# A change to a kernel

A Trainium2 kernel in raw Bass. Each change is traced through the code before it is run; then its result is given, and at the end why.

## The inputs

The reference program's inputs, by name, type and shape:

~~~text
x: float32 [16, 64, 256]
ctx_2048: float32 [16, 64, 256]
mask_BxS2_bk0: bool [16, 64]
g_xattn: float32 [2]
g_ffn: float32 [2]
L0_xattn_w: float32 [256]
L0_xattn_u: float32 [256]
L0_ffn_w_gate_up: float32 [2048, 256]
L0_ffn_w_proj: float32 [256, 1024]
L1_ffn_weight: float32 [256, 256]
L1_ffn_weight_scale: float32 []
L1_ffn_bias: float32 [256]
~~~

## The kernel

This version passes the check below. Parts that the changes do not touch are left out, as marked.

~~~python
from contextlib import ExitStack
import concourse.bass as bass
from concourse import mybir
from concourse.alu_op_type import AluOpType as ALU
ACT = mybir.ActivationFunctionType
AX_X = mybir.AxisListType.X
F32 = mybir.dt.float32
BF16 = mybir.dt.bfloat16
FP16 = mybir.dt.float16
U16 = mybir.dt.uint16
U32 = mybir.dt.uint32
U8 = mybir.dt.uint8
P = 128
LN_EPS = 1e-5
RMS_EPS = 2.0 ** -23
GROUP = 64
SCALE_MIN = 1e-8
WARM_FIRST = 9
WARM_SECOND = 4
WARM_THIRD = 8
WARM_FFN = 8
WARM_LAST = 6
WARM_BETWEEN = 3
BONUS_CAP = 60.0
FP8_MAX = 448.0
FP8_SCALE_MIN = 1e-7
FP8_LEAST_NORMAL = 2.0 ** -6
FP8_MAGIC = 1.5 * 2.0 ** 20
MASKED = 1e30
def gated_blocks(nc, x, ctx_in, mask, g_xattn, g_ffn, w_decay, u_bonus, w_gate_up, w_proj,
                 w_lin, w_lin_scale, b_lin, out):
    B, T, C = x.shape
    H = w_proj.shape[1]
    NTOK = B * T
    TILES = NTOK // P
    CHUNKS = 2
    TPC = TILES // CHUNKS
    CT = TPC * P
    BPC = B // CHUNKS
    CH = C // P
    HT = H // P
    RG = 4
    PAIRS = 6
    PARTS = [(0, TPC, 2), (TPC, 2, 7), (TPC + 2, 2, 6)]
    PART_UNITS = [(0, HT), (HT, HT // 2), (HT + HT // 2, HT // 2)]
    UNITS = 2 * HT
    XT_COUNT = (CH, CH + 1, CH + 2)
    XT_BANK = (3, 7)
    MIX_BANK = (2, 3, 4)
    MSQ_BANK = (2, 7, 4)
    GU_PAIRS = 4
    assert (C, T, H, CT) == (256, 64, 1024, 512)
    with ExitStack() as ctx:
        def sb(name, shape, dt=F32):
            return ctx.enter_context(nc.sbuf_tensor(name, shape, dt))
        def sem(name):
            return ctx.enter_context(nc.semaphore(name))
        ps = ctx.enter_context(nc.psum_tensor("ps", [P, 8, 512], F32))
        wgu_b = nc.dram_tensor("wgu_b", (2 * H, C), BF16)
        wp_b = nc.dram_tensor("wp_b", (C, H), BF16)
# ... lines 61 to 72 left out
        ident = sb("ident", [P, P])
# ... lines 74 to 127 left out
        E = sb("E", [P, TILES, P])
# ... lines 129 to 143 left out
        ET = wp_raw[:, 0, :]
# ... lines 145 to 155 left out
        wp_cast = sem("wp_cast")
# ... lines 157 to 183 left out
        G_ready = sem("G_ready")
# ... lines 185 to 189 left out
        y_ready = sem("y_ready")
# ... lines 191 to 200 left out
        wsum_ps = sem("wsum_ps")
        wsc_raw = sem("wsc_raw")
# ... lines 203 to 206 left out
        xlo_ready = sem("xlo_ready")
        gate_ps = sem("gate_ps")
        up_ps = sem("up_ps")
        sil_ready = sem("sil_ready")
        h_ready = sem("h_ready")
# ... lines 212 to 234 left out
        wl_f = sem("wl_f")
# ... lines 236 to 256 left out
        ROW_GROUPS = [0, 2, 1, 3]
        QUANT_ORDER = (0, 1, 4, 2, 3, 5)
        def gu_bank(n, up):
            return 4 + 2 * (n % 2) + up if n < HT else 4 + (2 * (n - HT) + up) % 3
        def part_of(n):
            return 0 if n < HT else 1 + (n - HT) // (HT // 2)
        def added(n):
            return n - HT - part_of(n) + 1
        def tiles_of(q):
            return slice(PARTS[q][0], PARTS[q][0] + PARTS[q][1])
        def cols_of(q):
            return slice(PARTS[q][0] * P, (PARTS[q][0] + PARTS[q][1]) * P)
        def by_half(a):
            return a.rearrange("p (c t) -> p c t", c=CH)
        def xqt_block(k):
            return by_half(xqt[:, k, :])
        def xqm_block(k):
            return by_half(xqm[:, k, :])
        def xq_block(k):
            return xq[:, :, 2 * k * P:2 * (k + 1) * P]
        block = ctx.enter_context(nc.Block())
        @block.sync
        def _(sp):
            for q in range(2):
                sp.dma_start(xs[:, 2 * q:2 * q + 2, :], x_t[:, 2 * q:2 * q + 2, :]).then_inc(in_x[q], 16)
            sp.dma_start(ctx_sb[:, 0:TPC, :], ctx_t[:, 0:TPC, :]).then_inc(in_ctx[0], 16)
            sp.dma_start(xs[:, TPC:TILES, :], x_t[:, TPC:TILES, :]).then_inc(in_x[2], 16)
            sp.dma_start(ctx_sb[:, TPC:TILES, :], ctx_t[:, TPC:TILES, :]).then_inc(in_ctx[1], 16)
            for p in range(GU_PAIRS):
                g = ROW_GROUPS[p]
                sp.wait_ge(wgu_cast[g], 16)
                for a in range(CH):
                    sp.dma_start(wT[:, p, a * 512:(a + 1) * 512], wgu_b[g * 512:(g + 1) * 512, a * P:(a + 1) * P],
                                 transpose=True).then_inc(in_wT[p], 16)
            sp.wait_ge(wp_cast, 16)
            for ht in range(HT):
                p, o = GU_PAIRS + ht // 4, (ht % 4) * C
                sp.dma_start(wT[:, p, o:o + C], wp_b[:, ht * P:(ht + 1) * P], transpose=True).then_inc(in_wT[p], 16)
            sp.dma_start(wlin_raw[:, :, :], wlin_t).then_inc(in_wlin, 16)
            for k in range(4):
# ... lines 297 to 300 left out
        def _(pool):
            own = [0]
            def link(ins):
                own[0] += 1
                ins.then_inc(own_p, 1)
                pool.wait_ge(own_p, own[0])
            pool.memset(ident[:, :], 0.0).then_inc(ident_0, 1)
            pool.wait_ge(ident_0, 1)
            pool.affine_select(out=ident[:, :], in_=ident[:, :], compare_op=ALU.not_equal, fill=1.0, base=0,
# ... lines 310 to 315 left out
            def cast_weights(g):
                pool.dma_start(wgu_b_rows[g], wgu_rows[g]).then_inc(wgu_cast[g], 16)
# ... lines 318 to 320 left out
            def power_and_shift(stage, first, n, count):
                tiles = slice(first, first + n)
                pool.wait_ge(mv_ready[stage], count)
                link(pool.tensor_scalar(ve[:, stage, tiles], mv[:, stage, tiles, 1], LN_EPS, 1.0, ALU.add, ALU.mult))
                link(pool.tensor_tensor(rstd[:, stage, tiles], ve[:, stage, tiles], minus_half[:, 0:n], ALU.pow))
                link(pool.tensor_scalar(nmean[:, tiles], mv[:, stage, tiles, 0], -1.0, 0.0, ALU.mult, ALU.add))
                pool.tensor_tensor(shift[:, tiles], nmean[:, tiles], rstd[:, stage, tiles],
                                   ALU.mult).then_inc(rstd_ready[stage], 1)
            def power(stage, first, n, count):
                tiles = slice(first, first + n)
                pool.wait_ge(mv_ready[stage], count)
                link(pool.tensor_scalar(ve[:, stage, tiles], mv[:, stage, tiles, 1], LN_EPS, 1.0, ALU.add, ALU.mult))
                pool.tensor_tensor(rstd[:, stage, tiles], ve[:, stage, tiles], minus_half[:, 0:n],
                                   ALU.pow).then_inc(rstd_ready[stage], 1)
            def add_bias(k, q):
                pool.wait_ge(xn_ready[3], q + 1)
                pool.tensor_tensor(res[:, 2 * k:2 * k + 2, :], res[:, 2 * k:2 * k + 2, :],
                                   bias_bc[:, :].unsqueeze(1).broadcast_to([P, 2, C]), ALU.add).then_inc(resb_ready, 1)
# ... lines 339 to 341 left out
            pool.memset(dec.rearrange("p c (b t) -> p c b t", t=T + 1)[:, :, :, 0:1], 0.0).then_inc(dec_0, 1)
            pool.wait_ge(dec_0, 2)
            pool.wait_ge(decay_exp, 1)
            for c in range(CH):
                pool.tensor_scalar(dec[:, c, :], dec[:, c, :], decay[:, c:c + 1], 0.0, ALU.mult,
                                   ALU.add).then_inc(dec_ready, 1)
            pool.memset(masked_bias[:, :], -MASKED).then_inc(edges_ready, 1)
            for g in ROW_GROUPS[2:]:
                cast_weights(g)
            power_and_shift(0, TPC, TPC, 2)
            pool.dma_start(wp_b[:, :], w_proj).then_inc(wp_cast, 16)
            pool.memset(ones_col[:, :], 1.0)
            pool.memset(E[:, :, :], 0.0).then_inc(edges_ready, 1)
            power_and_shift(1, 0, TPC, 1)
            pool.wait_ge(tg_ready, 1)
            pool.tensor_tensor(wls_tg[:, :], wls[:, :], tg[:, 3:4], ALU.mult).then_inc(wls_ready, 1)
            pool.wait_ge(in_bias, 16)
            pool.tensor_scalar(bg_row[:, :], b_row[:, :], tg[0:1, 3:4], 0.0, ALU.mult, ALU.add).then_inc(bias_ready, 1)
            def sum_squares(n):
                q = part_of(n)
                first = PART_UNITS[q][0]
                pool.wait_ge(sq_ready, n + 1)
                if n == first + 1:
                    pool.tensor_tensor(sqsum[:, q - 1, :], squares[first % 4], squares[n % 4], ALU.add).then_inc(sqsum_ready, 1)
                else:
                    pool.wait_ge(sqsum_ready, added(n - 1))
                    pool.tensor_tensor(sqsum[:, q - 1, :], sqsum[:, q - 1, :], squares[n % 4], ALU.add).then_inc(sqsum_ready, 1)
            def rms_power(q):
                pool.wait_ge(msq_ready, q + 1)
                pool.tensor_tensor(rinv[:, tiles_of(q)], msq[:, tiles_of(q)], minus_half[:, 0:PARTS[q][1]],
                                   ALU.pow).then_inc(rinv_ready, 1)
            def part_power(stage, q):
                power(stage, PARTS[q][0], PARTS[q][1], q + 1)
            part_power(1, 1)
            part_power(1, 2)
            rms_power(0)
            part_power(2, 0)
            for n in (HT + 1, HT + 2, HT + 3):
                sum_squares(n)
            rms_power(1)
            part_power(2, 1)
            sum_squares(HT + 5)
            part_power(3, 0)
            sum_squares(HT + 6)
            pool.wait_ge(bias_in, 1)
# ... lines 387 to 395 left out
        def _(act):
# ... lines 397 to 410 left out
            def front_value(h, c):
                act.wait_ge(vT_ready, CH * h + c + 1)
                act.activation(ctxT[:, c, h * CT:(h + 1) * CT], ps[:, 2 + c, :], ACT.Copy).then_inc(ctxT_ready, 1)
            def front_key(k):
                act.wait_ge(kT_ready, k + 1)
                act.activation(kv[:, k, 0, :, 1:T + 1], ps[:, k % CH, :].rearrange("p (b t) -> p b t", t=T),
                               ACT.Exp).then_inc(G_ready, 1)
            def invert(k):
                act.wait_ge(den_ready, k + 1)
                act.activation(den[:, k, :], den[:, k, :], ACT.Ln).then_inc(ln_den, 1)
                act.wait_ge(ln_den, k + 1)
                act.activation(den[:, k, :], den[:, k, :], ACT.Exp, scale=-1.0).then_inc(inv_ready, 1)
            def ln_apply(stage, first, n, count):
                act.wait_ge(rstd_ready[stage], count)
                for i in range(first, first + n):
                    ins = act.activation(xn[:, i, :], res[:, i, :], ACT.Identity, scale=rstd[:, stage, i:i + 1],
                                         bias=shift[:, i:i + 1])
                ins.then_inc(xn_ready_act, 1)
            def scales_in(p):
                act.wait_ge(wsum_ps, p + 1)
                bank = 4 + 2 * (p % 2)
                act.activation(wscale[:, p, :], ps[:, bank:bank + 2, :].rearrange("p a b -> p (a b)"), ACT.Copy,
                               scale=1.0 / GROUP).then_inc(wsc_raw, 1)
            def xn_high(g):
                act.wait_ge(xnT_ps, g + 1)
                if g < CH:
                    act.activation(xhi[:, 0, g, :], ps[:, 2 + g, :], ACT.Copy).then_inc(xhi_ready, 1)
                else:
                    o = (g - CH) * 2 * P
                    act.activation(xhi[:, 1, :, o:o + 2 * P], by_half(ps[:, XT_BANK[g - CH], :]), ACT.Copy).then_inc(xhi_ready, 1)
            def mask_in():
                act.wait_ge(edges_ready, 2)
                act.wait_ge(mask_ps_ready, 1)
                act.activation(mask_add.rearrange("p i m -> p (i m)"), mask_ps, ACT.Identity, scale=MASKED,
                               bias=masked_bias[:, 0:1]).then_inc(mask_ready, 1)
            front_value(0, 0)
            act.wait_ge(cols_ready, 2)
            act.activation(exp_out[:, :], exp_in[:, :], ACT.Exp).then_inc(decay_exp, 1)
            act.wait_ge(edges_ready, 1)
            front_key(0)
            front_value(0, 1)
            front_key(1)
            act.preload_act_table_set("natural_log_exp_and_others")
            mask_in()
            invert(0)
            front_value(1, 0)
            front_value(1, 1)
            scales_in(0)
            scales_in(1)
            invert(1)
            ln_apply(0, TPC, TPC, 2)
            front_key(CH)
            scales_in(2)
            front_key(CH + 1)
            act.preload_act_table_set("silu_and_others")
            ln_apply(1, 0, TPC, 1)
            scales_in(3)
            scales_in(4)
            xn_high(0)
            xn_high(1)
            scales_in(5)
            def silu(n):
                act.wait_ge(gate_ps, n + 1)
                if n >= 2:
                    act.wait_ge(h_ready, n - 1)
                act.activation(sil[:, n % 2, :], ps[:, gu_bank(n, 0), :], ACT.Silu).then_inc(sil_ready, 1)
            def square(n):
                act.wait_ge(h_ready, n + 1)
                if 4 <= n < HT + 3:
                    act.wait_ge(sq_used, n - 3)
                elif n == HT + 3:
                    act.wait_ge(msq_ps, 1)
                elif n >= HT + 4:
                    act.wait_ge(sqsum_ready, added(HT + 3))
                act.activation(squares[n % 4], hidden[n // HT][:, n % HT, :], ACT.Square).then_inc(sq_ready, 1)
            def project_weight(a):
                act.wait_ge(wq_ready, QUANT_ORDER.index(GU_PAIRS + a) + 1)
                act.activation(wpf[:, a, :], wT[:, GU_PAIRS + a, :], ACT.Copy).then_inc(wpf_ready, 1)
            def linear_weight():
                act.wait_ge(wlT_ps, 1)
                act.wait_ge(wls_ready, 1)
                act.activation(wl[:, :, :].rearrange("p c o -> p (c o)"), ps[:, 3, :], ACT.Copy, scale=wls_tg[:, 0:1])
                act.activation(wl_parts[:, 0, :, :].rearrange("p c o -> p (c o)"), ps[:, 3, :], ACT.Copy,
                               scale=wls_tg[:, 0:1]).then_inc(wl_f, 1)
            def bias_spread():
                act.wait_ge(bias_ps, 1)
                act.activation(bias_bc[:, :], ps[:, 0, 0:C], ACT.Copy).then_inc(bias_in, 1)
            def linear_middle():
                act.wait_ge(wl_rest, 1)
                act.activation(wl_parts[:, 1, :, :], wl_res[:, 0, :, :], ACT.Copy).then_inc(wl_mid, 1)
            def q_in(q):
                first, n, bank = PARTS[q]
                if q == 0:
                    for c in range(CH):
                        act.wait_ge(qT_ps, c + 1)
                        act.activation(qT[:, c, cols_of(q)], ps[:, bank + c, :], ACT.Copy).then_inc(qT_ready, 1)
                else:
                    act.wait_ge(qT_ps, XT_COUNT[q])
                    act.activation(qT[:, :, cols_of(q)], by_half(ps[:, bank, :]), ACT.Copy).then_inc(qT_ready, 1)
            def softmax_exp(q):
                act.wait_ge(scs_ready, q + 1)
                for s in range(2):
                    r = slice(64 * s, 64 * s + 64)
                    act.activation(E[r, tiles_of(q), 64 * s:64 * s + 64], scs[r, tiles_of(q), :], ACT.Exp).then_inc(E_ready, 1)
            def attn_in(q):
                first, n, bank = PARTS[q]
                act.wait_ge(ET_ps, q + 1)
                act.activation(ET[:, cols_of(q)], ps[:, bank + (q == 0), 0:n * P], ACT.Copy).then_inc(ET_ready, 1)
            def xn3_in(q):
                first, n, bank = PARTS[q]
                if q == 0:
                    for c in range(CH):
                        act.wait_ge(xn3T_ps, c + 1)
                        act.activation(xn3T[:, c, cols_of(q)], ps[:, bank + c, :], ACT.Copy).then_inc(xn3T_ready, 1)
                else:
                    act.wait_ge(xn3T_ps, XT_COUNT[q])
                    act.activation(xn3T[:, :, cols_of(q)], by_half(ps[:, bank, :]), ACT.Copy).then_inc(xn3T_ready, 1)
            for n in range(UNITS):
                silu(n)
                if n == 7:
                    project_weight(1)
                if n >= 1 and n not in (HT, HT + 4):
                    square(n - 1)
                if n == 1:
                    bias_spread()
                    linear_weight()
                if n == 2:
                    project_weight(0)
                if n in (3, 5):
                    act.preload_act_table_set("natural_log_exp_and_others")
                    invert(2 + n // 5)
                    act.preload_act_table_set("silu_and_others")
                if n == 7:
                    square(n)
                    xn_high(CH)
                    xn_high(CH + 1)
                if n == HT + 3:
                    q_in(0)
                    square(n)
                    act.preload_act_table_set("natural_log_exp_and_others")
                    softmax_exp(0)
                    act.preload_act_table_set("silu_and_others")
                if n == HT + 4:
                    attn_in(0)
# ... lines 555 to 576 left out
        def _(pe):
            def spread_rows():
                pe.wait_ge(in_w, 16)
                pe.wait_ge(in_rows, 64)
                for c in range(CH):
                    pe.matmul(ps[:, 6, 2 * c:2 * c + 2], wu_rows[0:2, c * P:(c + 1) * P], ident[0:2, 0:2], start=True, stop=True)
                pe.matmul(ps[:, 1, 4:9], ones_row[0:1, :], g_row[0:1, 0:5], start=True, stop=True).then_inc(cols_ps, 1)
            def spread_mask():
                pe.wait_ge(mask_row, 1)
                for half in range(2):
                    mm = pe.matmul(ps[64 * half:64 * half + 64, 7, :], ones_row_b[0:1, :], mb_row[0:1, :, half, :],
                                   start=True, stop=True)
                mm.then_inc(mask_ps_ready, 1)
            def front_values(h):
                pe.wait_ge(in_ctx[h], 16)
                for c in range(CH):
# ... lines 593 to 597 left out
                    t.then_inc(vT_ready, 1)
            def decay_row(h, c):
                if h == 0:
                    if c == 0:
                        pe.wait_ge(const_ready, 1)
                        pe.wait_ge(guard_row, 1)
                    if c == 1:
                        pe.wait_ge(tg_ready, 1)
                else:
                    pe.wait_ge(G_ready, CH * (h - 1) + c + 1)
                pe.matmul(ps[:, c, :], ngrow[0:1, c * P:(c + 1) * P], t_row[0:1, :],
                          start=True, stop=False, skip_group_check=True)
            def front_keys(h, c):
                if h == 0:
                    pe.wait_ge(xn_ready[0], 1)
                else:
                    pe.wait_ge(xn_ready_act, 1)
                for i in range(TPC):
                    mm = pe.matmul(ps[:, c, i * P:(i + 1) * P], xn[:, h * TPC + i, c * P:(c + 1) * P], ident[:, :],
                                   start=False, stop=(i == TPC - 1), skip_group_check=True)
                mm.then_inc(kT_ready, 1)
            def weight_sums(p):
                pe.wait_ge(wabs_ready, p + 1)
                bank = 4 + 2 * (p % 2)
                if p == 1:
                    pe.wait_ge(mask_ready, 1)
                    pe.wait_ge(cols_ready, 2)
                if p >= 2:
                    pe.wait_ge(wsc_raw, p - 1)
                for a in range(2):
                    mm = pe.matmul(ps[:, bank + a, :], group_ones[:, :], wabs[:, p, a * 512:(a + 1) * 512],
                                   start=True, stop=True)
                mm.then_inc(wsum_ps, 1)
            def spread_greatest():
                pe.wait_ge(amax_ready, 1)
                pe.transpose(ps[:, 4, 0:P], amax1[:, :].broadcast_to([P, P]), ident[:, :]).then_inc(aspread_ps, 1)
            def y_back(h):
                bank = 2 + h
                pe.wait_ge(y_ready, CH * (h + 1))
                if h == 0:
                    pe.wait_ge(ctxT_ready, CHUNKS * CH)
                else:
                    pe.wait_ge(wl_f, 1)
                    pe.wait_ge(sil_ready, HT - 1)
                for i in range(TPC):
                    for c in range(CH):
                        o = (i % 2) * C + c * P
                        t = pe.transpose(ps[:, bank + i // 2, o:o + P], y[:, CH * h + c, i * P:(i + 1) * P], ident[:, :])
                    if i % 2:
                        t.then_inc(yT_ready, 1)
            def first_half_xT():
                pe.wait_ge(res_ready[1], 1)
                pe.wait_ge(xn_ready_act, 2)
                for c in range(CH):
                    for i in range(TPC):
                        t = pe.transpose(ps[:, 2 + c, i * P:(i + 1) * P], xn[:, i, c * P:(c + 1) * P], ident[:, :])
                    t.then_inc(xnT_ps, 1)
            def second_half_xT(g):
                pe.wait_ge(res_ready[1], 2 + g)
                pe.wait_ge(xn_ready[1], 1 + g)
                if g == 0:
                    pe.wait_ge(wl_f, 1)
                else:
                    pe.wait_ge(h_ready, HT)
                for c in range(CH):
                    for i in range(2):
                        o = c * 2 * P + i * P
                        t = pe.transpose(ps[:, XT_BANK[g], o:o + P], xn[:, TPC + 2 * g + i, c * P:(c + 1) * P], ident[:, :])
                t.then_inc(xnT_ps, 1)
            def part_T(stage, q, ready):
                first, n, bank = PARTS[q]
                if stage == 2:
                    pe.wait_ge(xn_ready[2], q + 1)
                    if q == 0:
                        pe.wait_ge(xlo_ready, CH + 2)
                        pe.wait_ge(msq_ready, 1)
                    elif q == 1:
                        pe.wait_ge(msq_ready, 2)
                    else:
                        pe.wait_ge(h_ready, UNITS)
                else:
                    pe.wait_ge(res_ready[3], q + 1)
                    if q == 0:
                        pe.wait_ge(xn_ready[3], 1)
                    else:
                        pe.wait_ge(xn_ready[3], q + 1)
                for c in range(CH):
                    for i in range(n):
                        b, o = (bank + c, i * P) if q == 0 else (bank, c * 2 * P + i * P)
                        t = pe.transpose(ps[:, b, o:o + P], xn[:, first + i, c * P:(c + 1) * P], ident[:, :])
                    if q == 0 or c == CH - 1:
                        t.then_inc(ready, 1)
            def gate_up(n):
                j = n % HT
                if n < HT:
                    pe.wait_ge(wq_ready, 2 if j < 4 else 5)
                if n == 0:
                    pe.wait_ge(xlo_ready, CH)
                if n == 1:
                    pe.wait_ge(wsc_raw, PAIRS)
                if n >= HT and n == PART_UNITS[part_of(n)][0]:
                    pe.wait_ge(xlo_ready, CH + part_of(n))
                for up in range(2):
                    bank = gu_bank(n, up)
                    if n >= HT:
                        if up:
                            pe.wait_ge(sil_ready, n)
                        else:
                            pe.wait_ge(h_ready, n - 1)
                    elif n >= 2:
                        if up:
                            pe.wait_ge(h_ready, n - 1)
                        else:
                            pe.wait_ge(sil_ready, n - 1)
                    if n < HT:
                        blocks = [(j, 0, slice(0, CT), 0)]
                    else:
                        o = (part_of(n) - 1) * 2 * P
                        m = 2 * ((n - HT) % (HT // 2))
                        blocks = [(m, 0, slice(o, o + 2 * P), 1), (m + 1, 2 * P, slice(o, o + 2 * P), 1)]
                    for jj, d, cols, h in blocks:
                        p = 2 * (jj // 4) + up
                        out = ps[:, bank, d:d + cols.stop - cols.start]
                        for c in range(CH):
                            w = wT[:, p, c * 512 + (jj % 4) * P:c * 512 + (jj % 4 + 1) * P]
                            pe.matmul(out, w, xhi[:, h, c, cols], start=(c == 0), stop=False)
                            mm = pe.matmul(out, w, xlo[:, h, c, cols], start=False, stop=(c == CH - 1))
                    mm.then_inc(up_ps if up else gate_ps, 1)
            def project(n, halves=(0, 1)):
                q, j = part_of(n), n % HT
                if n == 0:
                    pe.wait_ge(bias_in, 1)
                if n == HT:
                    pe.wait_ge(res_ready[2], 1)
                pe.wait_ge(h_ready, n + 1)
                if q == 0:
                    pe.wait_ge(wpf_ready, 1 + j // 4)
                    for i in range(TPC):
                        o = (i % 2) * C
                        mm = pe.matmul(ps[:, i // 2, o:o + C], h0[:, j, i * P:(i + 1) * P],
                                       wpf[:, j // 4, (j % 4) * C:(j % 4 + 1) * C],
                                       start=(j == 0 and i % 2 == 0), stop=(j == HT - 1), skip_group_check=True)
                else:
                    m = 2 * ((n - HT) % (HT // 2))
                    for e in halves:
                        for i in range(2):
                            o = e * 2 * P + i * P
                            mm = pe.matmul(ps[:, q - 1, i * C:(i + 1) * C], h1[:, j, o:o + P],
                                           wpf[:, (m + e) // 4, ((m + e) % 4) * C:((m + e) % 4 + 1) * C],
                                           start=(m + e == 0 and i == 0), stop=(m + e == HT - 1), skip_group_check=True)
                if n + 1 == sum(PART_UNITS[q]) and halves[-1] == 1:
                    mm.then_inc(proj_ps, 1)
            def unit_squares(n):
                pe.wait_ge(sq_ready, n + 1)
                if n == 0:
                    pe.wait_ge(xlo_ready, CH)
                    pe.wait_ge(edges_ready, 3)
                for i in range(TPC):
                    mm = pe.matmul(ps[:, MSQ_BANK[0], i:i + 1], squares[n % 4][:, i * P:(i + 1) * P], ones_col[:, :],
                                   start=(n == 0 and i == 0), stop=(n == HT - 1), skip_group_check=True)
                if n == HT - 1:
                    mm.then_inc(msq_ps, 1)
                else:
                    mm.then_inc(sq_used, 1)
            def square_sums(q, src, first, last):
                bank = MSQ_BANK[q]
                for i in range(2):
                    for o in (i * P, 2 * P + i * P):
                        mm = pe.matmul(ps[:, bank, i:i + 1], src[:, o:o + P], ones_col[:, :],
                                       start=(first and i == 0 and o == 0), stop=last, skip_group_check=True)
                if last:
                    mm.then_inc(msq_ps, 1)
            def sums_second():
                pe.wait_ge(sqsum_ready, added(HT + 3))
                square_sums(1, sqsum[:, 0, :], True, True)
            def sums_third():
                pe.wait_ge(h_ready, UNITS)
                pe.wait_ge(sqsum_ready, added(UNITS - 2))
                square_sums(2, sqsum[:, 1, :], True, False)
                pe.wait_ge(sq_ready, UNITS)
                square_sums(2, squares[(UNITS - 1) % 4], False, True)
            def scores(q):
                first, n, bank = PARTS[q]
                pe.wait_ge(qT_ready, XT_COUNT[q])
                for i in range(n):
                    for s in range(2):
                        r = (first + i) * P + 64 * s
                        for c in range(CH):
                            mm = pe.matmul(ps[64 * s:64 * s + 64, bank, i * T:(i + 1) * T],
                                           qT[:, c, r:r + 64], ctxT[:, c, r:r + 64],
                                           start=(c == 0), stop=(c == CH - 1))
                mm.then_inc(sc_ps, 1)
# ... lines 790 to 806 left out
            def linear_weight():
                pe.wait_ge(in_wlin, 16)
                for c in range(CH):
                    for o in range(2):
                        t = pe.transpose(ps[:, 3, c * C + o * P:c * C + (o + 1) * P],
                                         wlin_raw[:, o, c * P:(c + 1) * P], ident[:, :])
                t.then_inc(wlT_ps, 1)
            def bias_back():
                pe.wait_ge(bias_ready, 1)
                pe.wait_ge(G_ready, CHUNKS * CH)
                pe.matmul(ps[:, 0, 0:C], ones_row[0:1, :], bg_row[0:1, :], start=True, stop=True).then_inc(bias_ps, 1)
            def residual_back(k):
                pe.wait_ge(resb_ready, k + 1)
                pe.matmul(ps[:, k, :], ident[:, :], res[:, 2 * k:2 * k + 2, :].rearrange("p i c -> p (i c)"),
                          start=True, stop=False, skip_group_check=True)
            def dummies(n, bank):
                for _ in range(n):
                    pe.matmul(ps[:, bank, :], warm[:, 0:P], warm[:, 0:512], start=True, stop=True)
            def keep_warm(n, bank, data):
                for _ in range(n):
                    pe.matmul(ps[:, bank, :], group_ones[:, :], data[:, 0, 0:512], start=True, stop=True)
# ... lines 828 to 833 left out
            front_values(0)
            front_keys(0, 0)
            decay_row(0, 1)
            front_keys(0, 1)
            spread_mask()
            front_values(1)
            pe.wait_ge(group_ready, 1)
            weight_sums(0)
            weight_sums(1)
            pe.wait_ge(G_ready, CH)
            dummies(WARM_THIRD, 1)
            y_back(0)
            decay_row(1, 0)
            front_keys(1, 0)
            decay_row(1, 1)
            front_keys(1, 1)
            weight_sums(2)
            weight_sums(3)
            weight_sums(4)
            pe.wait_ge(G_ready, CHUNKS * CH)
            dummies(WARM_FFN, 1)
            first_half_xT()
            weight_sums(5)
            gate_up(0)
            gate_up(1)
            linear_weight()
            bias_back()
            gate_up(2)
            gate_up(3)
            project(0)
            unit_squares(0)
            project(1)
            unit_squares(1)
            gate_up(4)
            gate_up(5)
            project(2)
            unit_squares(2)
            project(3)
            unit_squares(3)
            gate_up(6)
            unit_squares(4)
            gate_up(7)
            y_back(1)
            unit_squares(5)
            project(4)
            project(5)
            unit_squares(6)
            second_half_xT(0)
            project(6)
            second_half_xT(1)
            unit_squares(7)
            project(7)
            gate_up(8)
            gate_up(9)
            gate_up(10)
            project(8)
            gate_up(11)
            part_T(2, 0, qT_ps)
            project(9)
            scores(0)
            project(10)
            project(11)
            sums_second()
            gate_up(12)
            probs_back(0)
            gate_up(13)
            attend(0)
            project(12)
            part_T(2, 1, qT_ps)
            gate_up(14)
# ... lines 904 to 948 left out
        def _(dve):
            own = [0]
            def step(ins):
                own[0] += 1
                ins.then_inc(own_v, 1)
                return own[0]
            def after(count):
                dve.wait_ge(own_v, count)
            def ln_stats(stage, first, n):
                last = None
                for i in range(first, first + n):
                    if stage == 0 and i % 2 == 0 and i <= TPC:
                        dve.wait_ge(in_x[i // 2], 16)
                    now = step(dve.bn_stats(stats[:, i, :], res[:, i, :]))
                    if i > first:
                        after(last)
                        step(dve.bn_aggr(mv[:, stage, i - 1, :], stats[:, i - 1, :]))
                    last = now
                after(last)
                dve.bn_aggr(mv[:, stage, first + n - 1, :], stats[:, first + n - 1, :]).then_inc(mv_ready[stage], 1)
            def ln_apply(stage, first, n, count):
                dve.wait_ge(mv_ready[stage], count)
                dve.wait_ge(rstd_ready[stage], count)
                for i in range(first, first + n):
                    ins = dve.tensor_scalar(xn[:, i, :], res[:, i, :], mv[:, stage, i, 0:1], rstd[:, stage, i:i + 1],
                                            ALU.subtract, ALU.mult)
                ins.then_inc(xn_ready[stage], 1)
            def wkv(k):
                h, c = k // CH, k % CH
                v = ctxT[:, c, h * CT:(h + 1) * CT].rearrange("p (b t) -> p b t", t=T)
                def scan(w):
                    return dve.tensor_tensor_scan(sums[:, k, w, :, :].rearrange("p b t -> p (b t)"), dec[:, c, :],
                                                  kv[:, k, w, :, :].rearrange("p b t -> p (b t)"), 0.0, ALU.mult, ALU.add)
                def bonus_added(w):
                    return dve.scalar_tensor_tensor(out=ratio[:, w, k, :].rearrange("p (b t) -> p b t", t=T),
                                                    in0=kv[:, k, w, :, 1:T + 1], scalar=gain[:, c:c + 1],
                                                    in1=sums[:, k, w, :, 0:T], op0=ALU.mult, op1=ALU.add)
                dve.wait_ge(G_ready, k + 1)
                if k < CH:
                    dve.wait_ge(dec_ready, c + 1)
                scan(0).then_inc(scan_ready, 1)
                dve.wait_ge(ctxT_ready, k + 1)
                gv = step(dve.tensor_tensor(kv[:, k, 1, :, 1:T + 1], kv[:, k, 0, :, 1:T + 1], v, ALU.mult))
                dve.wait_ge(scan_ready, 2 * k + 1)
                bonus_added(0).then_inc(den_ready, 1)
                after(gv)
                scan(1).then_inc(scan_ready, 1)
                dve.wait_ge(scan_ready, 2 * k + 2)
                bonus_added(1).then_inc(Rv_ready, 1)
            def wkv_out(k):
                dve.wait_ge(Rv_ready, k + 1)
                dve.wait_ge(inv_ready, k + 1)
                dve.tensor_tensor(y[:, k, :], y[:, k, :], den[:, k, :], ALU.mult).then_inc(y_ready, 1)
            def residual(stage, first, n, bank, coef, count):
                for i in range(n):
# ... lines 1004 to 1008 left out
                dve.wait_ge(res_ready[stage], count)
            def mix_out(q):
                dve.wait_ge(tg_ready, 1)
                dve.wait_ge(yT_ready, 2 + q)
                residual(1, PARTS[q][0], PARTS[q][1], MIX_BANK[q], lambda i: tg[:, 0:1], q + 1)
            def weights_abs(p):
                dve.wait_ge(in_wT[p], 32 if p < GU_PAIRS else 64)
                dve.tensor_scalar(wabs[:, p, :].bitcast(U16), wT[:, p, :].bitcast(U16), 0x7FFF, None,
                                  ALU.bitwise_and).then_inc(wabs_ready, 1)
            def quant(n):
                p, b = QUANT_ORDER[n], n % 2
                dve.wait_ge(wsc_raw, p + 1)
                after(step(dve.tensor_scalar(wscale[:, p, :], wscale[:, p, :], SCALE_MIN, None, ALU.max)))
                if n >= 2:
                    dve.wait_ge(wq_ready, n - 1)
                after(step(dve.tensor_tensor(wmask[:, b, :], wscale[:, p, :], wabs[:, p, :], ALU.subtract)))
                dve.tensor_tensor(wsign[:, b, :], wmask[:, b, :], wabs[:, p, :], ALU.is_lt)
                after(step(dve.tensor_tensor(wmask[:, b, :], wabs[:, p, :], wmask[:, b, :], ALU.add)))
                after(step(dve.tensor_tensor(wmask[:, b, :], wmask[:, b, :], wsign[:, b, :], ALU.mult)))
                dve.scalar_tensor_tensor(out=wT[:, p, :].bitcast(U32), in0=wT[:, p, :].bitcast(U32), scalar=sign_bits[:, 0:1],
                                         in1=wmask[:, b, :].bitcast(U32), op0=ALU.bitwise_and,
                                         op1=ALU.bitwise_or).then_inc(wq_ready, 1)
            def xn_low(g):
                dve.wait_ge(xhi_ready, g + 1)
                if g < CH:
                    dve.tensor_tensor(xlo[:, 0, g, :], ps[:, 2 + g, :], xhi[:, 0, g, :], ALU.subtract).then_inc(xlo_ready, 1)
                else:
                    o = (g - CH) * 2 * P
                    dve.tensor_tensor(xlo[:, 1, :, o:o + 2 * P], by_half(ps[:, XT_BANK[g - CH], :]), xhi[:, 1, :, o:o + 2 * P],
                                      ALU.subtract).then_inc(xlo_ready, 1)
            def ffn_mul(n):
                dve.wait_ge(sil_ready, n + 1)
                dve.wait_ge(up_ps, n + 1)
                dve.tensor_tensor(hidden[n // HT][:, n % HT, :], ps[:, gu_bank(n, 1), :], sil[:, n % 2, :],
                                  ALU.mult).then_inc(h_ready, 1)
            def mean_square(q):
                dve.wait_ge(msq_ps, q + 1)
                dve.tensor_scalar(msq[:, tiles_of(q)], ps[:, MSQ_BANK[q], 0:PARTS[q][1]], 1.0 / H, RMS_EPS, ALU.mult,
                                  ALU.add).then_inc(msq_ready, 1)
            def ffn_coef(q):
                dve.wait_ge(rinv_ready, q + 1)
                after(step(dve.tensor_scalar(rcoef[:, tiles_of(q)], rinv[:, tiles_of(q)], tg[:, 2:3], None, ALU.mult)))
            def ffn_out(q):
                dve.wait_ge(proj_ps, q + 1)
                residual(2, PARTS[q][0], PARTS[q][1], (0, 0, 1)[q], lambda i: rcoef[:, i:i + 1], q + 1)
# ... lines 1054 to 1065 left out
            def softmax_out(q):
                tiles = tiles_of(q)
                dve.wait_ge(E_ready, 2 * (q + 1))
                after(step(dve.tensor_reduce(ssum[:, tiles], E[:, tiles, :], AX_X, ALU.add)))
                after(step(dve.reciprocal(sinv[:, tiles], ssum[:, tiles])))
                after(step(dve.scalar_tensor_tensor(out=scoef[:, tiles], in0=sinv[:, tiles], scalar=tg[:, 1:2],
                                                    in1=valid[:, tiles], op0=ALU.mult, op1=ALU.mult)))
            def attn_out(q):
                first, n, bank = PARTS[q]
                dve.wait_ge(att_ps, q + 1)
                residual(3, first, n, bank, lambda i: scoef[:, i:i + 1], q + 1)
            def linear_rest():
                dve.wait_ge(wl_f, 1)
                dve.tensor_tensor(wl_res[:, 0, :, :], wl[:, :, :], wl_parts[:, 0, :, :], ALU.subtract).then_inc(wl_rest, 1)
            def linear_last():
                dve.wait_ge(wl_rest, 1)
                dve.wait_ge(wl_mid, 1)
                dve.tensor_tensor(wl_parts[:, 2, :, :], wl_res[:, 0, :, :], wl_parts[:, 1, :, :], ALU.subtract).then_inc(wl_ready, 1)
            def part_stats(stage, q):
                ln_stats(stage, PARTS[q][0], PARTS[q][1])
            def part_apply(stage, q):
                ln_apply(stage, PARTS[q][0], PARTS[q][1], q + 1)
            def greatest(q):
                first, n, _ = PARTS[q]
                dve.wait_ge(xn_ready[3], q + 1)
                return step(dve.tensor_reduce(amax[:, q:q + 1], xn[:, first:first + n, :].rearrange("p i c -> p (i c)"),
                                              AX_X, ALU.max, apply_absolute_value=True))
# ... lines 1093 to 1104 left out
            ln_apply(0, 0, TPC, 1)
            dve.wait_ge(cols_ps, 1)
            n1 = step(dve.tensor_scalar(guard[:, :], wcol, 0.0, None, ALU.max))
            dve.tensor_scalar(exp_in[:, 0:CH], wcol, 0.0, None, ALU.min).then_inc(cols_ready, 1)
            after(n1)
            after(step(dve.tensor_tensor(bonus[:, :], ucol, guard[:, :], ALU.add)))
            dve.tensor_scalar(exp_in[:, CH:2 * CH], bonus[:, :], BONUS_CAP, -BONUS_CAP, ALU.min,
                              ALU.max).then_inc(cols_ready, 1)
            wkv(0)
            ln_stats(0, TPC, TPC)
            weights_abs(0)
            weights_abs(1)
            wkv(1)
            wkv_out(0)
            wkv_out(1)
            weights_abs(2)
            weights_abs(3)
            weights_abs(4)
            mix_out(0)
            ln_stats(1, 0, TPC)
            quant(0)
            weights_abs(5)
            quant(1)
            xn_low(0)
            xn_low(1)
            quant(2)
            for n in range(UNITS):
                ffn_mul(n)
                if n == 1:
                    wkv(2)
                if n == 3:
                    quant(3)
                    wkv_out(2)
                    quant(4)
                    wkv(3)
                if n == 5:
                    wkv_out(3)
                    quant(5)
                    for q in range(1, 3):
                        mix_out(q)
                        ln_stats(1, PARTS[q][0], 2)
                if n == 7:
                    for q in range(1, 3):
                        part_apply(1, q)
                    xn_low(CH)
                    xn_low(CH + 1)
                    mean_square(0)
                    ffn_coef(0)
                    ffn_out(0)
                if n == 8:
                    part_stats(2, 0)
                    dve.wait_ge(mask_ready, 1)
                    after(step(dve.tensor_reduce(valid[:, :], mask_add[:, :, :], AX_X, ALU.max)))
                    dve.tensor_scalar(valid[:, :], valid[:, :], 0.0, None, ALU.is_ge)
                if n == 9:
                    part_apply(2, 0)
                if n == 10:
                    linear_rest()
                if n == 11:
# ... lines 1164 to 1203 left out
            def exponent(k):
                dve.wait_ge(xqb_ready, k + 1)
                return step(dve.tensor_scalar(xqe[:, k, :].bitcast(U16), xqe[:, k, :].bitcast(U16), 0x7F80, None,
                                              ALU.bitwise_and))
            def rounder(k, e):
                after(e)
                return step(dve.tensor_scalar(xqm[:, k, :], xqe[:, k, :], FP8_LEAST_NORMAL, FP8_MAGIC, ALU.max, ALU.mult))
            def shifted(k, m):
                after(m)
                dve.scalar_tensor_tensor(out=xqt_block(k), in0=xn3T[:, :, 2 * k * P:2 * (k + 1) * P],
                                         scalar=finv[:, 0:1], in1=xqm_block(k), op0=ALU.mult,
                                         op1=ALU.add).then_inc(xqt_ready, 1)
            def rounded(k):
                dve.wait_ge(xqt_ready, k + 1)
                dve.tensor_tensor(xq_block(k), xqt_block(k), xqm_block(k), ALU.subtract).then_inc(xq_ready, 1)
# ... lines 1219 to 1225 left out
_INS = ['x', 'ctx_2048', 'mask_BxS2_bk0', 'g_xattn', 'g_ffn', 'L0_xattn_w', 'L0_xattn_u', 'L0_ffn_w_gate_up',
        'L0_ffn_w_proj', 'L1_ffn_weight', 'L1_ffn_weight_scale', 'L1_ffn_bias']
_OUTS = [((16, 64, 256), 'float32')]
def kernel(**inputs):
# ... lines 1230 to 1235 left out
    for name in _INS:
# ... lines 1237 to 1240 left out
        args.append(nc.dram_tensor(f"in_{name}_dram", a.shape, _mybir.dt.from_np(a.dtype), kind="ExternalInput").ap())
    for i, (shape, dtype) in enumerate(_OUTS):
        dt = _mybir.dt.from_np(_np.dtype(dtype))
        args.append(nc.dram_tensor(f"out_{i}_dram", shape, dt, kind="ExternalOutput").ap())
# ... lines 1245 to 1249 left out
~~~

## The check

Each version is built for the chip and then run in the instruction-level simulator with its race detector on. The run must end, and the outputs must be finite and agree with the reference within bounds. A version can fail by a data race, a semaphore race, a deadlock, NaN or inf, wrong values, a read of memory that it has not written, or a refusal by the build. The simulator fills memory that was never written with NaN and refuses most reads of bytes that still belong to an earlier tile.

## Change 1, to the kernel above

~~~diff
--- before.py
+++ after.py
@@ -16,9 +16,9 @@
 GROUP = 64
 SCALE_MIN = 1e-8
 WARM_FIRST = 9
-WARM_SECOND = 4
+WARM_SECOND = 3
 WARM_THIRD = 8
-WARM_FFN = 8
+WARM_FFN = 10
 WARM_LAST = 6
 WARM_BETWEEN = 3
 BONUS_CAP = 60.0
@@ -46,7 +46,7 @@
     UNITS = 2 * HT
     XT_COUNT = (CH, CH + 1, CH + 2)
     XT_BANK = (3, 7)
-    MIX_BANK = (2, 3, 4)
+    MIX_BANK = (2, 3, 7)
     MSQ_BANK = (2, 7, 4)
     GU_PAIRS = 4
     assert (C, T, H, CT) == (256, 64, 1024, 512)
@@ -348,8 +348,8 @@
             pool.memset(masked_bias[:, :], -MASKED).then_inc(edges_ready, 1)
             for g in ROW_GROUPS[2:]:
                 cast_weights(g)
+            pool.dma_start(wp_b[:, :], w_proj).then_inc(wp_cast, 16)
             power_and_shift(0, TPC, TPC, 2)
-            pool.dma_start(wp_b[:, :], w_proj).then_inc(wp_cast, 16)
             pool.memset(ones_col[:, :], 1.0)
             pool.memset(E[:, :, :], 0.0).then_inc(edges_ready, 1)
             power_and_shift(1, 0, TPC, 1)
@@ -373,8 +373,8 @@
             def part_power(stage, q):
                 power(stage, PARTS[q][0], PARTS[q][1], q + 1)
             part_power(1, 1)
+            rms_power(0)
             part_power(1, 2)
-            rms_power(0)
             part_power(2, 0)
             for n in (HT + 1, HT + 2, HT + 3):
                 sum_squares(n)
@@ -452,22 +452,22 @@
             front_key(1)
             act.preload_act_table_set("natural_log_exp_and_others")
             mask_in()
-            invert(0)
             front_value(1, 0)
             front_value(1, 1)
+            invert(0)
             scales_in(0)
             scales_in(1)
             invert(1)
+            scales_in(2)
             ln_apply(0, TPC, TPC, 2)
             front_key(CH)
-            scales_in(2)
+            ln_apply(1, 0, TPC, 1)
             front_key(CH + 1)
-            act.preload_act_table_set("silu_and_others")
-            ln_apply(1, 0, TPC, 1)
             scales_in(3)
-            scales_in(4)
             xn_high(0)
             xn_high(1)
+            scales_in(4)
+            act.preload_act_table_set("silu_and_others")
             scales_in(5)
             def silu(n):
                 act.wait_ge(gate_ps, n + 1)
@@ -527,8 +527,6 @@
                     act.activation(xn3T[:, :, cols_of(q)], by_half(ps[:, bank, :]), ACT.Copy).then_inc(xn3T_ready, 1)
             for n in range(UNITS):
                 silu(n)
-                if n == 7:
-                    project_weight(1)
                 if n >= 1 and n not in (HT, HT + 4):
                     square(n - 1)
                 if n == 1:
@@ -536,13 +534,16 @@
                     linear_weight()
                 if n == 2:
                     project_weight(0)
+                if n == 5:
+                    project_weight(1)
                 if n in (3, 5):
                     act.preload_act_table_set("natural_log_exp_and_others")
                     invert(2 + n // 5)
                     act.preload_act_table_set("silu_and_others")
                 if n == 7:
+                    xn_high(CH)
                     square(n)
-                    xn_high(CH)
+                if n == HT + 1:
                     xn_high(CH + 1)
                 if n == HT + 3:
                     q_in(0)
@@ -631,18 +632,23 @@
             def spread_greatest():
                 pe.wait_ge(amax_ready, 1)
                 pe.transpose(ps[:, 4, 0:P], amax1[:, :].broadcast_to([P, P]), ident[:, :]).then_inc(aspread_ps, 1)
-            def y_back(h):
-                bank = 2 + h
-                pe.wait_ge(y_ready, CH * (h + 1))
-                if h == 0:
+            def y_back(q):
+                first, n, _ = PARTS[q]
+                bank = MIX_BANK[q]
+                if q == 0:
+                    pe.wait_ge(y_ready, CH)
                     pe.wait_ge(ctxT_ready, CHUNKS * CH)
+                elif q == 1:
+                    pe.wait_ge(y_ready, 2 * CH)
+                    pe.wait_ge(wl_f, 1)
                 else:
-                    pe.wait_ge(wl_f, 1)
-                    pe.wait_ge(sil_ready, HT - 1)
-                for i in range(TPC):
+                    pe.wait_ge(h_ready, HT)
+                k = CH * (first // TPC)
+                for i in range(n):
                     for c in range(CH):
                         o = (i % 2) * C + c * P
-                        t = pe.transpose(ps[:, bank + i // 2, o:o + P], y[:, CH * h + c, i * P:(i + 1) * P], ident[:, :])
+                        col = (first + i) % TPC * P
+                        t = pe.transpose(ps[:, bank + i // 2, o:o + P], y[:, k + c, col:col + P], ident[:, :])
                     if i % 2:
                         t.then_inc(yT_ready, 1)
             def first_half_xT():
@@ -655,10 +661,6 @@
             def second_half_xT(g):
                 pe.wait_ge(res_ready[1], 2 + g)
                 pe.wait_ge(xn_ready[1], 1 + g)
-                if g == 0:
-                    pe.wait_ge(wl_f, 1)
-                else:
-                    pe.wait_ge(h_ready, HT)
                 for c in range(CH):
                     for i in range(2):
                         o = c * 2 * P + i * P
@@ -693,8 +695,8 @@
                     pe.wait_ge(wq_ready, 2 if j < 4 else 5)
                 if n == 0:
                     pe.wait_ge(xlo_ready, CH)
-                if n == 1:
-                    pe.wait_ge(wsc_raw, PAIRS)
+                if n < 2:
+                    pe.wait_ge(wsc_raw, PAIRS - 1 + n)
                 if n >= HT and n == PART_UNITS[part_of(n)][0]:
                     pe.wait_ge(xlo_ready, CH + part_of(n))
                 for up in range(2):
@@ -840,58 +842,57 @@
             pe.wait_ge(group_ready, 1)
             weight_sums(0)
             weight_sums(1)
-            pe.wait_ge(G_ready, CH)
-            dummies(WARM_THIRD, 1)
+            decay_row(1, 0)
+            decay_row(1, 1)
             y_back(0)
-            decay_row(1, 0)
+            weight_sums(2)
             front_keys(1, 0)
-            decay_row(1, 1)
             front_keys(1, 1)
-            weight_sums(2)
             weight_sums(3)
+            first_half_xT()
             weight_sums(4)
+            weight_sums(5)
             pe.wait_ge(G_ready, CHUNKS * CH)
-            dummies(WARM_FFN, 1)
-            first_half_xT()
-            weight_sums(5)
+            dummies(WARM_FFN, 0)
             gate_up(0)
             gate_up(1)
             linear_weight()
             bias_back()
             gate_up(2)
-            gate_up(3)
             project(0)
             unit_squares(0)
+            gate_up(3)
             project(1)
             unit_squares(1)
-            gate_up(4)
-            gate_up(5)
             project(2)
             unit_squares(2)
             project(3)
+            gate_up(4)
             unit_squares(3)
+            gate_up(5)
+            project(4)
             gate_up(6)
             unit_squares(4)
+            project(5)
+            unit_squares(5)
+            y_back(1)
             gate_up(7)
-            y_back(1)
-            unit_squares(5)
-            project(4)
-            project(5)
+            project(6)
             unit_squares(6)
             second_half_xT(0)
-            project(6)
+            project(7)
+            unit_squares(7)
+            gate_up(8)
+            y_back(2)
+            gate_up(9)
+            project(8)
+            gate_up(10)
             second_half_xT(1)
-            unit_squares(7)
-            project(7)
-            gate_up(8)
-            gate_up(9)
-            gate_up(10)
-            project(8)
+            project(9)
             gate_up(11)
             part_T(2, 0, qT_ps)
-            project(9)
+            project(10)
             scores(0)
-            project(10)
             project(11)
             sums_second()
             gate_up(12)
@@ -1111,18 +1112,18 @@
             dve.tensor_scalar(exp_in[:, CH:2 * CH], bonus[:, :], BONUS_CAP, -BONUS_CAP, ALU.min,
                               ALU.max).then_inc(cols_ready, 1)
             wkv(0)
-            ln_stats(0, TPC, TPC)
             weights_abs(0)
             weights_abs(1)
             wkv(1)
             wkv_out(0)
             wkv_out(1)
+            ln_stats(0, TPC, TPC)
             weights_abs(2)
-            weights_abs(3)
-            weights_abs(4)
             mix_out(0)
             ln_stats(1, 0, TPC)
+            weights_abs(3)
             quant(0)
+            weights_abs(4)
             weights_abs(5)
             quant(1)
             xn_low(0)
@@ -1131,26 +1132,30 @@
             for n in range(UNITS):
                 ffn_mul(n)
                 if n == 1:
+                    quant(3)
                     wkv(2)
                 if n == 3:
-                    quant(3)
+                    quant(4)
                     wkv_out(2)
-                    quant(4)
+                    quant(5)
+                if n == 5:
                     wkv(3)
-                if n == 5:
                     wkv_out(3)
-                    quant(5)
-                    for q in range(1, 3):
-                        mix_out(q)
-                        ln_stats(1, PARTS[q][0], 2)
+                    mix_out(1)
+                    ln_stats(1, PARTS[1][0], 2)
+                if n == 6:
+                    part_apply(1, 1)
                 if n == 7:
-                    for q in range(1, 3):
-                        part_apply(1, q)
                     xn_low(CH)
-                    xn_low(CH + 1)
                     mean_square(0)
                     ffn_coef(0)
                     ffn_out(0)
+                    mix_out(2)
+                    ln_stats(1, PARTS[2][0], 2)
+                if n == 8:
+                    part_apply(1, 2)
+                if n == 9:
+                    xn_low(CH + 1)
                 if n == 8:
                     part_stats(2, 0)
                     dve.wait_ge(mask_ready, 1)
~~~

### Trace

1. Inventory, in diff order.
- Constants: `WARM_SECOND` becomes 3 and `WARM_FFN` 10. `MIX_BANK[2]` moves from 4 to 7.
- Pool: the `wp_b` cast DMA is issued before `power_and_shift(0, TPC, TPC, 2)`, and `rms_power(0)` before `part_power(1, 2)`.
- ACT front: `invert(0)`, `scales_in(2..4)`, `ln_apply(1, ...)`, `xn_high` and the silu preload are reordered.
- ACT loop: `project_weight(1)` moves to n=5; `xn_high(CH)` goes before `square(7)`; `xn_high(CH + 1)` moves to n=9.
- PE: `y_back` takes three parts (banks 2/3, 3, 7); `second_half_xT` loses its `wl_f` and `h_ready` waits; `gate_up` waits on `wsc_raw` 5, then 6; the issue order changes and the dummies go to bank 0.
- DVE: statistics, weights, quantisation, mixing and applying are reordered.

2. Does moving `ln_stats(0, TPC, TPC)` behind `wkv_out(1)` close a cycle through `mask_in`? `wkv_out(0)` needs `invert(0)`, which follows `mask_in` and its `edges_ready` 2. Pool's `E` memset sits behind `power_and_shift(0, ...)`, which needs those very statistics. If only the two printed increments existed, this would hang. However, `unit_squares(0)` waits for 3, so a third increment exists in unprinted Pool lines. It cannot be at Pool's tail, since `sum_squares` for units past 8 precedes that and itself needs later PE work. It therefore precedes the memset of `masked_bias`, which is the second increment. `mask_in` needs only that one, and it comes before `power_and_shift`. No cycle.

3. PE front. `decay_row(1, 0)` waits for `G_ready` 1 and `decay_row(1, 1)` for 2, so ACT has read banks 0 and 1 before they are restarted. `y_back(0)` needs `y_ready` 2 and `ctxT_ready` 4. ACT reaches `front_value(1, 1)`, then `invert(0)`, `scales_in(0)`, `scales_in(1)` and `invert(1)`, all fed by PE work issued earlier. The open accumulations in banks 0/1 are untouched by `y_back(0)` (2/3) and `weight_sums(2)` (4/5, after `wsc_raw` 1).

4. `scales_in(2)` needs `weight_sums(2)`, hence `weights_abs(2)`, which DVE issues before `mix_out(0)`: available. `ln_apply(0)` then feeds both `front_keys(1, *)`. ACT's `ln_apply(1, 0, TPC, 1)`, before `front_key(CH + 1)`, needs DVE `mix_out(0)` and `ln_stats`, which need only `y_back(0)`. It overwrites xn tiles 0–3, while `front_keys(1, 1)` reads 4–7; readers of 0–3 ended before `kT_ready` 2, awaited by `front_key(1)`.

5. Weight counts: `weight_sums(3)` needs `wabs_ready` 4 and `wsc_raw` 2; `weight_sums(4)` needs 5 and 3; `weight_sums(5)` needs 6 and 4. `weights_abs(3)`, `(4)` and `(5)` precede `xn_low(0)` on DVE, while `scales_in(3)` precedes `xn_high(0)` on ACT, so neither blocks. `quant(0)` and `quant(1)` need `wsc_raw` 1 and 2; `quant(2)` has p=4 and needs 5, met by `scales_in(4)`.

6. Is the weaker first `gate_up` wait enough? Unit 0 writes banks 4/5, last read by `scales_in(4)`, increment 5. Unit 1 writes 6/7 and waits for 6. The waits match the banks. Dummies in bank 0 follow `G_ready` 4, after `front_key(2)` read it; `bias_back` restarts it in TensorE order.

7. FFN, first trips. `project(0)` needs `wpf_ready` 1; `project_weight(0)` comes after `silu(2)`, and `gate_up(2)` is issued before `project(0)`. `project(3)` needs `h_ready` 4, after `gate_up(3)`. DVE's n=3 tail runs `quant(4)`, `wkv_out(2)`, `quant(5)`; `invert(2)` has `den_ready` 3 from n=1. `gate_up(4)` needs `wq_ready` 5, reached there.

8. Middle trip. `project(4)` needs `wpf_ready` 2: ACT n=5 runs `silu(5)`, `square(4)`, then `project_weight(1)`, needing `wq_ready` 6 from `quant(5)`. `gate_up(5)` precedes `project(4)`, and `square(4)` needs `sq_used` 1, long given. `invert(3)` needs `wkv(3)`, now after multiplication 5, which needs only `silu(5)`. `unit_squares(5)` needs `square(5)`, then `y_back(1)` sees `y_ready` 4.

9. New `y_back` indices. For q=1: first 4, k=2, columns 0 and 128, bank 3. For q=2: first 6, k=2, columns 256 and 384, bank 7. `yT_ready` reaches 2, 3, 4, matching `mix_out`'s `2 + q`. For q=2 there is no `y_ready` wait, but PE already waited for 4 in `y_back(1)`. `residual` is partly left out; its bank argument is printed.

10. Banks 3 and 7. `y_back(1)` waits for `wl_f`, after ACT's bank 3 reads. `second_half_xT(0)` waits for `res_ready[1]` 2, after DVE read bank 3, so its removed wait is covered. Bank 7's last early user is unit 7's up product, read by `ffn_mul(7)`; `y_back(2)` waits `h_ready` 8. Units 8 onward use `4 + (...) % 3`, banks 4–6. `second_half_xT(1)` waits for `res_ready[1]` 3, after the mix read. The Trainium skill's PSUM page makes bank collisions an error; these waits separate the engines.

11. Late ordering around n=7. PE runs `unit_squares(6)`, `second_half_xT(0)`, `project(7)`, `unit_squares(7)`, `gate_up(8)`, `y_back(2)`. ACT runs `square(6)`, `xn_high(2)`, `square(7)`; DVE runs `xn_low(2)`, `mean_square(0)`, `ffn_out(0)`, `mix_out(2)`. `gate_up(8)` needs `xlo_ready` 3, given first. Pool gives statistics 2, then `rms_power(0)`, then statistics 3, exactly DVE's order; the former order would have blocked `ffn_coef(0)`.

12. n=8 to 11. `project(8)` needs `res_ready[2]` 1 and `h_ready` 9; `mix_out(2)` before multiplication 8 is fed by `y_back(2)`, issued earlier. `second_half_xT(1)` needs `part_apply(1, 2)` at n=8. ACT at n=9 runs `square(8)` (`sq_used` 5), then `xn_high(3)`; DVE runs `xn_low(3)`, then `part_apply(2, 0)`. `project(9)` needs `h_ready` 10, before `xn_low(3)`. `part_T(2, 0)` waits for `xlo_ready` 4 before writing bank 3, and it precedes `sums_second` in bank 7. `scores(0)` needs `q_in(0)`, which needs `square(10)`, hence multiplication 10 only.

13. Activation tables: both early inverts and both later keys use Ln/Exp before the silu preload; `invert(2)` and `invert(3)` keep their own preloads. The `wp_b` cast is still announced by `wp_cast`. Buffer aliases in unprinted allocations and the bodies of `attend` and `probs_back` are left out. No printed order contradicts them.

14. Weighing: no fault found. The riskiest new access is `y_back(2)` in bank 7, closed by `pe.wait_ge(h_ready, HT)` before it and `res_ready[1]` 3 after it. The forecast is a pass, with unseen aliases as the residual risk.

Verdict before the run: it passes the check (chance of passing: 82 in 100).

### Result

The version passed the check. It also gave the right result on a Trainium2 chip.

## Why change 1 passed

A near version failed with a data race:

~~~text
PsumBankConflict: PSUM bank conflict (core 0): PE WRITE(ps) and the earlier Activation READ(ps) both use PSUM bank 4, partitions 0-31, and nothing orders them: the earlier instruction is Activation instruction #39 and engine PE is only synchronized with Activation instructions through #38.
Prior Instruction I-269 : ACT Activation wait:S[wsum_ps]>=5 out=[dt.bfloat16@wscale_set+4096:[[6144, 128], [1, 1024]]] in=[dt.float32@ps_set+2048:[[4096, 128], [1, 1024]], 0, 0.015625, 0] func=ActivationFunctionType.Copy  update:S[wsc_raw]++1
[cut]
~~~

From that version to this one:

~~~diff
--- before.py
+++ after.py
@@ -19,5 +19,5 @@
 WARM_SECOND = 3
 WARM_THIRD = 8
-WARM_FFN = 8
+WARM_FFN = 10
 WARM_LAST = 6
 WARM_BETWEEN = 3
@@ -467,6 +467,6 @@
             xn_high(0)
             xn_high(1)
+            scales_in(4)
             act.preload_act_table_set("silu_and_others")
-            scales_in(4)
             scales_in(5)
             def silu(n):
@@ -696,6 +696,6 @@
                 if n == 0:
                     pe.wait_ge(xlo_ready, CH)
-                if n == 1:
-                    pe.wait_ge(wsc_raw, PAIRS)
+                if n < 2:
+                    pe.wait_ge(wsc_raw, PAIRS - 1 + n)
                 if n >= HT and n == PART_UNITS[part_of(n)][0]:
                     pe.wait_ge(xlo_ready, CH + part_of(n))
~~~

The easiest place to break was `gate_up(0)` writing banks 4 and 5. Their last reader is `scales_in(4)`: p=4 gives `bank = 4 + 2 * (p % 2)` = 4, and it reads two banks.

In the first kernel that reader stood before `xn_high(0)`, so `xlo_ready` 2, which needs both `xhi_ready` increments, also covered it. Here it stands after `xn_high(1)`, so `pe.wait_ge(xlo_ready, CH)` no longer does. Nor does `wq_ready` 2, since `quant(0)` and `quant(1)` need only `wsc_raw` 1 and 2.

The closing line is `pe.wait_ge(wsc_raw, PAIRS - 1 + n)`: 5 for unit 0, the increment of `scales_in(4)`, and 6 for unit 1, whose banks 6 and 7 `scales_in(5)` reads.

The near version waited only `if n == 1`. Its message names the ACT side: I-269 waits `wsum_ps` 5, reads element 2048 (4 × 512, bank 4), and writes at 4096 (4 × 1024). PE was synchronized through #38, likely `xn_high(1)`, but not through #39. The PE instruction is cut off; likely it is the first matmul of `gate_up(0)`.

The rule, from the message, is that accesses by two engines to one PSUM bank and partitions must be ordered. The PSUM page supports it as a hardware collision.

The trace in hindsight. Step 6 decided it: it matched waits 5 and 6 to the banks.

Step 1, "the dummies go to bank 0": of the printed calls only `dummies(WARM_FFN, ...)` moves there; `dummies(WARM_THIRD, 1)` is deleted.

Step 4, "which need only `y_back(0)`": `mix_out(0)` also waits `tg_ready` 1.

Step 8, "which needs only `silu(5)`": `ffn_mul(5)` also waits `up_ps` 6.

Step 12, "hence multiplication 10 only": `square(10)` also waits `sq_used` 7, and `silu(11)` precedes `q_in(0)` on ACT, which waits `qT_ps` too.

None of these extra waits closes a cycle.

Step 2 inferred a third `edges_ready` increment from left-out lines. Step 10 relied on the partly omitted `residual`. The pass shows no hang or reported race there in the simulator, but does not reveal those lines. Step 14 named bank 7 as riskiest; the near run shows a race at bank 4.

To carry over. When a PSUM reader is moved behind the instruction whose completion indirectly released its bank, check that the bank's next writer now waits on that reader's own semaphore count, or on another increment that covers it.
